# A change to a kernel

A Trainium2 kernel in raw Bass. Each change is traced through the code before it is run; then its result is given, and at the end why.

## The inputs

From the reference program:

~~~python
kernel_name = 'mk_vit_tower_d2_tok_img768_r4_ec25e6'
~~~

The reference program's inputs, by name, type and shape:

~~~text
x: float32 [16, 3, 96, 96]
L0_tok_ln1_g: float32 [768]
L0_tok_ln1_b: float32 [768]
L0_tok_W: float32 [768, 192]
L0_tok_b: float32 [192]
L0_tok_ln2_g: float32 [192]
L0_tok_ln2_b: float32 [192]
L0_tok_cls_token: float32 [192]
L0_tok_pos_embed: float32 [1, 37, 192]
L0_attn_log_slope: float32 [12]
L0_attn_Wq: float32 [192, 192]
L0_attn_Wk: float32 [192, 192]
L0_attn_Wv: float32 [192, 192]
L0_attn_Wo: float32 [192, 192]
L0_attn_Wg1: float32 [192, 16]
L0_attn_Wg2: float32 [16, 192]
L0_attn_ln_w: float32 [192]
L0_attn_ln_b: float32 [192]
L0_ffn_norm1_w: float32 [192]
L0_ffn_w_qkv: float32 [192, 1152]
L0_ffn_w_out: float32 [768, 192]
L0_ffn_norm2_w: float32 [192]
L0_ffn_w_router: float32 [192, 16]
L0_ffn_w_gate_up: float32 [16, 192, 768]
L0_ffn_w_down: float32 [16, 384, 192]
L1_attn_w_qkv: float32 [576, 192]
L1_attn_g_qkv: float32 [192]
L1_attn_w_proj: float32 [192, 192]
L1_attn_g_proj: float32 [192]
L1_ffn_gate_weight: float32 [8, 192]
L1_ffn_gate_bias: float32 [8]
L1_ffn_w1: float32 [8, 128, 192]
L1_ffn_w2: float32 [8, 192, 128]
L1_ffn_w3: float32 [8, 128, 192]
L1_ffn_sw1: float32 [128, 192]
L1_ffn_sw2: float32 [192, 128]
L1_ffn_sw3: float32 [128, 192]
~~~

## The kernel

This version passes the check below. Parts that the changes do not touch are left out, as marked.

~~~python
from contextlib import ExitStack
import numpy as np
import concourse.bass as bass
from concourse import mybir
ALU = mybir.AluOpType
ACT = mybir.ActivationFunctionType
AX = mybir.AxisListType
F32 = mybir.dt.float32
BF16 = mybir.dt.bfloat16
U32 = mybir.dt.uint32
IMAGES = 16
PATCHES = 36
SEQ = PATCHES + 1
PER_TILE = 3
ROWS = PER_TILE * SEQ
TILES = -(-IMAGES // PER_TILE)
GROUP = 3
GROUPS = TILES // GROUP
COLS = GROUP * ROWS
TOKENS = IMAGES * SEQ
E = 192
KH = E // 2
# ... lines 23 to 29 left out
EXPERTS0, FF0 = 16, 384
EXPERTS1, FF1 = 8, 128
MASKED = -1e30
MAGIC = 1.5 * 2.0 ** 23
RING = 4
BLOCK = 128
ASSIGNED = 2 * TOKENS
BLOCKS = (ASSIGNED + EXPERTS0 * (BLOCK - 1)) // BLOCK
# ... lines 38 to 48 stand in the diff
    CONST_AT[_name] = (_at, _width)
    _at += _width
CONST_WIDTH = _at
LN_PATCH, LN_EMBED, LN_H0, LN_DECAY, LN_H1, RMS_GQA, RMS_MOE, LN_H2, RMS_TERN, RMS_PROJ, LN_H3 = range(11)
NORMS = 11
EPS = {n: 1e-6 if n in (RMS_GQA, RMS_MOE) else 1e-5 for n in range(NORMS)}
def live_cols(g):
    return min(COLS, TOKENS - g * COLS)
# ... lines 57 to 63 left out
def vit_tower(nc, consts, patches, w_patch, ln1_gb, rows_e, pos_rows, cls_rows, slopes, wqk1, wvo1, wg1, wg2,
              norm_cols, wqk2, wv2, wout2, wrouter0, w_gate_up, w_down, w_tern, g_tern, w_gate1, gate_bias,
              w13, w2, out):
    with ExitStack() as ctx:
        S = Semaphores(nc, ctx)
# ... lines 69 to 76 stand in the diff
        wqk1_sb = sb("wqk1_sb", [KH, 2, 2, 3, 128])
        wvo1_sb = sb("wvo1_sb", [KH, 2, 2, E])
        wg1_sb = sb("wg1_sb", [KH, 2, 16])
        wg2_sb = sb("wg2_sb", [16, E])
        ncol_sb = sb("norm_cols_sb", [KH, 2, 2])
# ... lines 82 to 90 left out
        def const(name, rows=128):
            at, width = CONST_AT[name]
            return c_sb[0:rows, at:at + width]
# ... lines 94 to 98 left out
        ones = sb("ones", [128, 128])
# ... lines 100 to 102 left out
        tern_abs = sb("tern_abs", [KH, 2])
# ... lines 104 to 107 left out
        area_c = sb("area_c", [128, 8 * TILES * ROWS])
        area_d = sb("area_d", [128, 12 * COLS])
        def part(area, at, rows, pattern, **sizes):
            n = 1
            for size in sizes.values():
                n *= size
            return area[0:rows, at:at + n].rearrange(f"rows ({pattern}) -> rows {pattern}", **sizes)
# ... lines 115 to 127 left out
        xn = sb("xn", [ROWS, TILES, E])
# ... lines 129 to 150 left out
        hh = z0
        m_t = x_t
        lg = sb("lg", [ROWS, TILES, EXPERTS0])
# ... lines 154 to 160 stand in the diff
        hot_bf = sb("hot_bf", [ROWS, TILES, EXPERTS0], BF16)
        over = sb("over", [ROWS, EXPERTS0, MORE])
        share = sb("share", [ROWS, 4, EXPERTS0])
        slot_f = sb("slot_f", [ROWS, 2, TILES, 1])
        slot_u = sb("slot_u", [ROWS, 2, TILES], U32)
        over_f = sb("over_f", [1, OVERFLOW, EXPERTS0])
        over_n = sb("over_n", [1, OVERFLOW])
        over_u = sb("over_u", [1, OVERFLOW], U32)
        used_u = sb("used_u", [1, 1], U32)
        pair_w = sb("pair_w", [ROWS, 2, TILES])
# ... lines 171 to 182 stand in the diff
        amax = sb("amax", [ROWS, TILES, 4])
        q_int = sb("q_int", [ROWS, TILES, E], BF16)
        q_int_t = area_d[0:KH, 4 * COLS:6 * COLS].bitcast(BF16).rearrange("p (c n) -> p c n", c=2)
        qa = y0
        qb = z0
        diag = part(area_d, 6 * COLS + TILES * HEADS * (HD1 + 1), ROWS, "s n", s=2, n=ROWS)
        dq = area_d[:, 0:TILES * ROWS]
# ... lines 190 to 196 stand in the diff
        def tile_cols(t):
            return slice(t * ROWS, (t + 1) * ROWS)
        def group_tiles(g):
            return range(g * GROUP, (g + 1) * GROUP)
        def gt(g):
            return slice(g * GROUP, (g + 1) * GROUP)
        def gcols(g, n=COLS):
            return slice(g * COLS, g * COLS + n)
        def on_tiles(ap, n=GROUP):
            return ap.unsqueeze(1).to_broadcast([ap.shape[0], n, ap.shape[1]])
        def along(ap, n):
            return ap.unsqueeze(2).to_broadcast([ap.shape[0], ap.shape[1], n])
        slot_of = {}
        ring = {"uses": 0, "freed": [[] for _ in range(RING)]}
        def take(pe, key, *freed_by):
            n = ring["uses"] % RING
            for s, value in ring["freed"][n]:
                pe.wait_ge(S[s], value)
            ring["freed"][n] = list(freed_by)
            ring["uses"] += 1
            slot_of[key] = psum[n]
            return psum[n]
        def nth(norm, g):
            return GROUPS * norm + g + 1
        def late_needed(engine):
            used = engine.value_load(used_u[0:1, 0:1], min_val=0, max_val=OVERFLOW)
            return used > len(STAGES["first"]) - EXPERTS0
        block = ctx.enter_context(nc.Block())
        @block.tensor
        def _(pe):
            mm, tr = nc.tensor.matmul, nc.tensor.transpose
            def rows_to_columns(src, g, key, ready, *freed_by):
                slot = take(pe, key, *freed_by)
                for c in range(2):
                    for i, t in enumerate(group_tiles(g)):
                        last = tr(slot[0:KH, c, i * ROWS:(i + 1) * ROWS], src[:, t, c * KH:(c + 1) * KH],
                                  ident[0:ROWS, 0:ROWS])
                last.then_inc(S[ready], 1)
# ... lines 235 to 263 left out
            for g in range(GROUPS):
                pe.wait_ge(S["x_normed"], g + 1)
# ... lines 266 to 320 left out
            for g in range(GROUPS):
                pe.wait_ge(S["x_normed"], 2 + g + 1)
# ... lines 323 to 369 left out
            def attend2(t):
# ... lines 371 to 373 left out
                for p in range(HEADS):
                    kv = p // 4
                    at = (p % 6) * (HD2 + 1)
# ... lines 377 to 401 left out
            for g in range(GROUPS):
                pe.wait_ge(S["o2_t_act"], 3 * g + 3)
                pe.wait_ge(S["o2_t_dve"], 3 * g + 2)
                slot = take(pe, ("attn2", g), ("hh_ready", g + 1))
                for i, t in enumerate(group_tiles(g)):
                    for c in range(6):
                        last = mm(by_tile(slot)[:, i, :], o2_t[:, c, tile_cols(t)], wout2_sb[:, c, :],
                                  start=(c == 0), stop=(c == 5))
# ... lines 410 to 416 stand in the diff
            def feed_up(n, w, sub, columns):
                for part in range(2):
                    slot = take(pe, ("ff", n, part), ("ff_silu" if part == 0 else "ff_hidden", n + 1))
# ... lines 420 to 423 left out
                    last.then_inc(S["ff_up"], 1)
            def feed_down(n, down, pieces, hidden_after):
                for g in range(GROUPS):
                    slot = take(pe, ("down", n, g), ("ff_added", GROUPS * n + g + 1))
                    pe.wait_ge(S["ff_hidden"], hidden_after)
                    for i, t in enumerate(group_tiles(g)):
                        rows = min(ROWS, TOKENS - t * ROWS)
# ... lines 431 to 433 left out
                    last.then_inc(S["ff_down"], 1)
            pe.wait_ge(S["hot_ready"], 1)
            slot = take(pe, "ranks", ("slots_ready", 1))
            for t in range(TILES + 1):
                at = slot[0:ROWS, 0, t * EXPERTS0:(t + 1) * EXPERTS0]
                for u in range(min(t + 1, TILES)):
                    rows = min(ROWS, TOKENS - u * ROWS)
# ... lines 441 to 446 stand in the diff
                    pe.wait_ge(S[f"{when}_in{n % XB}"], 16 * (n // XB + 1))
                    slot = take(pe, (when, "turned", n), (f"{when}_columns", n + 1))
                    for c in range(2):
                        last = tr(slot[0:KH, 0, c * BLOCK:(c + 1) * BLOCK], xb[:, n % XB, c * KH:(c + 1) * KH], ident)
                    last.then_inc(S[f"{when}_turned"], 1)
                def block_up(n):
                    pe.wait_ge(S[f"{when}_columns"], n + 1)
                    pe.wait_ge(S[f"{when}_up_loaded{n % UP_SLOTS}"], 16 * (n // UP_SLOTS + 1))
                    slot = take(pe, (when, "up", n), (f"{when}_hidden", n + 1))
                    for gate_or_up in range(2):
                        for m in range(FF0 // 128):
                            at = gate_or_up * FF0 + m * 128
                            for c in range(2):
                                last = mm(slot[:, gate_or_up, m * BLOCK:(m + 1) * BLOCK],
                                          wgu_sb[:, n % UP_SLOTS, c, at:at + 128], xb_t[:, n % 2, c, :],
                                          start=(c == 0), stop=(c == 1))
                        last.then_inc(S[f"{when}_up"], 1)
                def block_down(n):
                    pe.wait_ge(S[f"{when}_hidden"], n + 1)
                    pe.wait_ge(S[f"{when}_down_loaded{n % DOWN_SLOTS}"], 16 * (n // DOWN_SLOTS + 1))
                    slot = take(pe, (when, "down", n), (f"{when}_out", n + 1))
                    for c in range(3):
                        last = mm(slot[:, 0, 0:E], hid_t[:, n % 2, c, :], wdn_sb[:, n % DOWN_SLOTS, c, :],
                                  start=(c == 0), stop=(c == 2))
                    last.then_inc(S[f"{when}_down"], 1)
                turn_block(0)
                for n in range(len(blocks) + 1):
                    if n + 1 < len(blocks):
                        turn_block(n + 1)
                    if n < len(blocks):
                        block_up(n)
                    if n >= 1:
                        block_down(n - 1)
                pe.wait_ge(S[f"{when}_out"], len(blocks))
                ring["freed"] = [[] for _ in range(RING)]
            pe.wait_ge(S["slots_ready"], 1)
            late = late_needed(pe)
# ... lines 484 to 492 stand in the diff
                view = slot[:].bitcast(BF16)
                for c in range(2):
                    for i, t in enumerate(group_tiles(g)):
                        last = tr(view[0:KH, c, i * 112:i * 112 + ROWS], q_int[:, t, c * KH:(c + 1) * KH],
# ... lines 497 to 507 left out
            for g in range(GROUPS):
                pe.wait_ge(S["ints_t_ready"], g + 1)
                for m in range(3):
                    slot = take(pe, ("qk3", g, m), ("qk3_scaled", 3 * g + m + 1))
                    for b in range(2):
                        for c in range(2):
                            at = b * 384 + m * 128
# ... lines 515 to 559 left out
            for g in range(GROUPS):
                pe.wait_ge(S["x_normed"], 6 + g + 1)
# ... lines 562 to 573 left out
        def _(sp):
            def load(dst, src, sem):
                sp.dma_start(dst, src).then_inc(S[sem], 16)
# ... lines 577 to 590 left out
            load(wqk2_sb[:], wqk2.rearrange("(c p) m n -> p c m n", p=KH), "w_attn2_loaded")
            load(wv2_sb[:], wv2.rearrange("(c p) n -> p c n", p=KH), "w_attn2_loaded")
            load(wout2_sb[:], wout2.rearrange("(c p) n -> p c n", p=128), "w_attn2_loaded")
            load(wr0_sb[:], wrouter0.rearrange("(c p) n -> p c n", p=KH), "w_attn2_loaded")
            load(wt_sb[:], w_tern.rearrange("(c p) n -> p c n", p=KH), "w_tern_loaded")
# ... lines 596 to 607 stand in the diff
                if n < len(STAGES[when]):
                    if n >= UP_SLOTS:
                        sp.wait_ge(S[f"{when}_up"], 2 * (n - UP_SLOTS + 1))
                    load(wgu_sb[:, n % UP_SLOTS], w_gate_up[expert_of(STAGES[when][n])].rearrange("(c p) n -> p c n", p=KH),
                         f"{when}_up_loaded{n % UP_SLOTS}")
            def load_down(when, n):
                if n < len(STAGES[when]):
                    if n >= DOWN_SLOTS:
                        sp.wait_ge(S[f"{when}_down"], n - DOWN_SLOTS + 1)
                    load(wdn_sb[:, n % DOWN_SLOTS], w_down[expert_of(STAGES[when][n])].rearrange("(c p) n -> p c n", p=128),
                         f"{when}_down_loaded{n % DOWN_SLOTS}")
            def load_block(when, n):
                if n >= len(STAGES[when]):
# ... lines 621 to 626 stand in the diff
                for n in range(UP_SLOTS):
                    load_up(when, n)
                    load_down(when, n)
# ... lines 630 to 644 stand in the diff
            late = late_needed(sp)
# ... lines 646 to 655 stand in the diff
            for t in range(TILES):
                rows = min(ROWS, TOKENS - t * ROWS)
                sp.wait_ge(S["ff_added"], GROUPS * (EXPERTS1 + 1) - (GROUPS - 1 - t // GROUP))
                sp.dma_start(out[t * ROWS:t * ROWS + rows, :], h[3][0:rows, t, :]).then_inc(S["stored"], 16)
            sp.wait_ge(S["stored"], 16 * TILES)
        @block.gpsimd
        def _(pool):
            def power(norm, g):
# ... lines 664 to 670 stand in the diff
            nc.gpsimd.memset(v2[:, :, :, HD2:HD2 + 1], 1.0).then_inc(S["pool_consts"], 1)
            pool.wait_ge(S["pool_consts"], 1)
            power(LN_PATCH, 0)
# ... lines 674 to 681 left out
            nc.gpsimd.tensor_tensor(add_rows[:], add_rows[:], pos_sb[:], ALU.add).then_inc(S["embed_rows"], 1)
            pool.wait_ge(S["embed_rows"], 2)
            nc.gpsimd.tensor_tensor(add_rows[:], add_rows[:], cls_sb[:], ALU.add).then_inc(S["embed_rows"], 1)
            nc.gpsimd.tensor_copy(causal_bf[:], const("causal", ROWS))
            nc.gpsimd.tensor_copy(block_bf[:], const("block", ROWS))
            nc.gpsimd.tensor_copy(before_bf[:], const("before"))
            nc.gpsimd.tensor_copy(ident_bf[:], ident).then_inc(S["masks_made"], 1)
            for norm in (LN_EMBED, LN_H0, LN_DECAY, LN_H1):
                for g in range(GROUPS):
                    power(norm, g)
                    if norm == LN_H0:
                        pool.wait_ge(S["h0_ready"], g + 1)
                        nc.gpsimd.tensor_tensor(h[1][:, gt(g), :], h[0][:, gt(g), :], on_tiles(re_sb[:, 4, :]),
                                                ALU.add).then_inc(S["h0_shifted"], 1)
# ... lines 696 to 710 left out
            for g in range(GROUPS):
                power(RMS_MOE, g)
                pool.wait_ge(S["hh_ready"], g + 1)
                nc.gpsimd.tensor_tensor(h[2][:, gt(g), :], h[1][:, gt(g), :], hh[:, gt(g), :],
                                        ALU.add).then_inc(S["h2_base"], 1)
            pool.wait_ge(S["slots_cleared"], 16)
            pool.wait_ge(S["slots_ready"], 1)
            for t in range(TILES):
                rows = min(ROWS, TOKENS - t * ROWS)
# ... lines 720 to 738 stand in the diff
        @block.scalar
        def _(act):
            fn = nc.scalar.activation
# ... lines 742 to 753 left out
            def columns(key, turned, n, g, dst, ready, scale=1.0):
                act.wait_ge(S[turned], n)
                fn(dst[:, :, gcols(g)], slot_of[key][0:KH, :, 0:COLS], ACT.Copy, scale=scale).then_inc(S[ready], 1)
            for g in range(GROUPS):
                columns(("x0_t", g), "x_turned", g + 1, g, x_t, "x_t_ready")
            for g in range(GROUPS):
                for m in range(3):
                    act.wait_ge(S["qk1_done"], 3 * g + m + 1)
                    fn(qk1[:, :, m, gcols(g)], slot_of[("qk1", g, m)][:, :, 0:COLS], ACT.Silu).then_inc(S["qk1_silu"], 1)
                act.wait_ge(S["v1_done"], g + 1)
                fn(v1[:, gt(g), :], by_tile(slot_of[("v1", g)]), ACT.Silu).then_inc(S["v1_silu"], 1)
                act.wait_ge(S["gate1_done"], g + 1)
                fn(gate1[:, gt(g), :], by_tile(slot_of[("gate1", g)]), ACT.Tanh, scale=0.5).then_inc(S["gate1_tanh"], 1)
# ... lines 767 to 769 left out
            for g in range(GROUPS):
                act.wait_ge(S["x_turned"], 2 + g + 1)
# ... lines 772 to 790 left out
            def exps(n, unit, heads, src, scale):
# ... lines 792 to 794 left out
                for i in range(heads):
                    at = (8 if heads == 4 else 6) * unit + i
# ... lines 797 to 818 left out
            for g in range(GROUPS):
                act.wait_ge(S["x_turned"], 4 + g + 1)
# ... lines 821 to 823 left out
                last.then_inc(S["m_t_ready"], 1)
            act.wait_ge(S["top0_ready"], 1)
            fn(pair_w[:, 1, :], rt[0][:, :, 0], ACT.Exp).then_inc(S["router_exp"], 1)
            def run_blocks(when):
                blocks = STAGES[when]
                def block_columns(n):
                    act.wait_ge(S[f"{when}_turned"], n + 1)
                    if n >= 2:
                        act.wait_ge(S[f"{when}_up"], 2 * (n - 1))
                    for c in range(2):
                        last = fn(xb_t[:, n % 2, c, :], slot_of[(when, "turned", n)][0:KH, 0, c * BLOCK:(c + 1) * BLOCK],
                                  ACT.Copy, scale=ncol_sb[:, c, 1:2])
                    last.then_inc(S[f"{when}_columns"], 1)
                block_columns(0)
                for n in range(len(blocks)):
                    if n + 1 < len(blocks):
                        block_columns(n + 1)
                    act.wait_ge(S[f"{when}_up"], 2 * n + 1)
                    if n >= 2:
                        act.wait_ge(S[f"{when}_hidden"], n - 1)
                    fn(sb_silu[:, n % 2, :], slot_of[(when, "up", n)][:, 0, 0:3 * BLOCK],
                       ACT.Silu).then_inc(S[f"{when}_silu"], 1)
            act.wait_ge(S["slots_ready"], 1)
            late = late_needed(act)
# ... lines 848 to 850 left out
            def silu(n):
                act.wait_ge(S["ff_up"], 2 * n + 1)
                if n >= 2:
                    act.wait_ge(S["ff_hidden"], n - 1)
# ... lines 855 to 857 left out
                last.then_inc(S["ff_silu"], 1)
# ... lines 859 to 865 left out
            for g in range(GROUPS):
                int_columns(g, g)
                act.wait_ge(S["dq_done"], 3 * g + 3)
                fn(dq[:, gcols(g)], slot_of[("dq", g)][:, 0, 0:COLS], ACT.Copy).then_inc(S["dq_ready"], 1)
# ... lines 870 to 887 left out
        def _(dve):
            v = nc.vector
            link = {"n": 0}
            def after(ins):
                link["n"] += 1
                ins.then_inc(S["dve_step"], 1)
                dve.wait_ge(S["dve_step"], link["n"])
            def statistics(norm, g, src, square=False, pieces=1):
# ... lines 896 to 903 left out
                if square:
                    after(v.tensor_tensor(vt[:, norm, gt(g)], mv[:, norm, gt(g), 0], mv[:, norm, gt(g), 0], ALU.mult))
                    v.scalar_tensor_tensor(ve[:, norm, gt(g)], vt[:, norm, gt(g)], EPS[norm], mv[:, norm, gt(g), 1],
                                           ALU.add, ALU.add).then_inc(S["norm_var"], 1)
                else:
                    v.tensor_scalar(ve[:, norm, gt(g)], mv[:, norm, gt(g), 1], EPS[norm], None,
                                    ALU.add).then_inc(S["norm_var"], 1)
            def second_moment(norm, of, g):
# ... lines 912 to 914 left out
                v.tensor_scalar(ve[:, norm, gt(g)], vt[:, norm, gt(g)], EPS[norm], None,
                                ALU.add).then_inc(S["norm_var"], 1)
            def normalise(norm, g, dst, src, centre=True):
                dve.wait_ge(S["norm_rstd"], nth(norm, g))
                for i, t in enumerate(group_tiles(g)):
                    r = rstd[:, norm, t:t + 1]
                    if centre:
                        last = v.tensor_scalar(dst[:, i, :], src[:, i, :], mv[:, norm, t, 0:1], r, ALU.subtract, ALU.mult)
                    else:
                        last = v.tensor_scalar(dst[:, i, :], src[:, i, :], r, None, ALU.mult)
                return last
            for g in range(GROUPS):
                dve.wait_ge(S[f"patch_loaded{g}"], 16 * GROUP)
                statistics(LN_PATCH, g, patch_x[:, gt(g), :], pieces=2)
            for g in range(GROUPS):
                normalise(LN_PATCH, g, patch_x[:, gt(g), :], patch_x[:, gt(g), :]).then_inc(S["patch_normed"], 1)
# ... lines 931 to 935 left out
            for g in range(GROUPS):
                for u in range(PCH // 2):
                    c = 2 * u
                    dve.wait_ge(S["patch_turned"], 3 * g + u + 1)
                    v.tensor_scalar(patch_t[:, c, gcols(g)], slot_of[("patch_t", g, u)][:, 0, 0:COLS],
                                    ln1_sb[:, 0, c:c + 1], ln1_sb[:, 1, c:c + 1], ALU.mult,
                                    ALU.add).then_inc(S["patch_t_dve"], 1)
            dve.wait_ge(S["rows_loaded"], 48)
            for g in range(GROUPS):
                dve.wait_ge(S["embed_done"], g + 1)
                v.tensor_tensor(y0[:, gt(g), :], by_tile(slot_of[("embed", g)]), on_tiles(re_sb[:, 0, :]),
                                ALU.add).then_inc(S["embed_biased"], 1)
# ... lines 948 to 950 left out
            for g in range(GROUPS):
                after(normalise(LN_EMBED, g, z0[:, gt(g), :], y0[:, gt(g), :]))
                after(v.tensor_tensor(z0[:, gt(g), :], z0[:, gt(g), :], on_tiles(gm_rows[:]), ALU.mult))
                v.tensor_tensor(h[0][:, gt(g), :], z0[:, gt(g), :], on_tiles(add_rows[:]),
                                ALU.add).then_inc(S["h0_ready"], 1)
                dve.wait_ge(S["h0_ready"], g + 1)
                statistics(LN_H0, g, h[0][:, gt(g), :])
            for g in range(GROUPS):
                normalise(LN_H0, g, xn[:, gt(g), :], h[0][:, gt(g), :]).then_inc(S["x_normed"], 1)
            for g in range(GROUPS):
                dve.wait_ge(S["g1_done"], g + 1)
                v.tensor_copy(g1_t[:, gcols(g)], slot_of[("g1", g)][0:16, 0, 0:COLS]).then_inc(S["g1_copied"], 1)
            dve.wait_ge(S["decay_ready"], 1)
            for g in range(GROUPS):
# ... lines 965 to 975 left out
                v.scalar_tensor_tensor(o_rows[:, gt(g), :], gate1[:, gt(g), :], 1.0, by_tile(slot_of[("decay_out", g)]),
                                       ALU.add, ALU.mult).then_inc(S["o1_gated"], 1)
# ... lines 978 to 980 left out
            for g in range(GROUPS):
# ... lines 982 to 986 left out
                v.tensor_tensor(h[1][:, gt(g), :], h[1][:, gt(g), :], z0[:, gt(g), :], ALU.add).then_inc(S["h1_ready"], 1)
# ... lines 988 to 992 left out
            for g in range(GROUPS):
                normalise(RMS_GQA, g, xn[:, gt(g), :], x2[:, gt(g), :], centre=False).then_inc(S["x_normed"], 1)
            sin = const("sin").rearrange("p (a s) -> p a s", a=2)
            for g in range(GROUPS):
                for u in range(4):
# ... lines 998 to 1007 left out
                    v.tensor_tensor(qk2[:, 2 * u:2 * u + 2, gcols(g)], rsin[:, n % 2], rcos[:, n % 2],
                                    ALU.add).then_inc(S["qk2_rotated"], 1)
            def negative_max(n, unit, views, scale):
                dve.wait_ge(S["score_done"], 2 * n + unit + 1)
                src, banks, per = views
                at = 8 * unit if per != 3 else 6 * unit
                dst = nmax[:, n % TILES, at:at + banks * per].rearrange("p (b i) -> p b i", b=banks)
# ... lines 1015 to 1025 left out
            def scaled2(t):
# ... lines 1027 to 1030 left out
                v.tensor_tensor(o2[:, t, :].rearrange("p (b i d) -> p b i d", b=2, d=HD2), src[:, :, :, 0:HD2],
                                rs.unsqueeze(3).to_broadcast([ROWS, 2, 6, HD2]), ALU.mult).then_inc(S["o2_scaled"], 1)
# ... lines 1033 to 1047 left out
            for g in range(GROUPS):
                dve.wait_ge(S["attn2_done"], g + 1)
                v.tensor_tensor(hh[:, gt(g), :], by_tile(slot_of[("attn2", g)]), x2[:, gt(g), :],
                                ALU.add).then_inc(S["hh_ready"], 1)
# ... lines 1052 to 1058 stand in the diff
            dve.wait_ge(S["logits0_copied"], 2)
            for t in range(TILES):
                last = v.max(top[:, t, :], lg[:, t, :])
            after(last)
# ... lines 1063 to 1070 left out
            v.tensor_tensor(hot_bf[:], hot[:, 0], hot[:, 1], ALU.add).then_inc(S["hot_ready"], 1)
            v.tensor_tensor(rt[0][:, :, 0:1], top[:, :, 1:2], top[:, :, 0:1], ALU.subtract).then_inc(S["top0_ready"], 1)
# ... lines 1073 to 1088 left out
            v.scalar_tensor_tensor(rt[2][:], rank, float(BLOCK), on_tiles(share[:, 3, :], TILES), ALU.is_ge, ALU.mult)
            after(v.tensor_tensor(rt[3][:], rank, on_tiles(const("own_slot", ROWS), TILES), ALU.add))
            after(v.tensor_tensor(rt[2][:], rt[2][:], rt[3][:], ALU.add))
            for k in range(2):
                last = v.tensor_tensor(hot[:, k], hot[:, k], rt[2][:], ALU.mult)
# ... lines 1094 to 1150 stand in the diff
                v.tensor_reduce(tern_abs[:, n:n + 1], wt_sb[:, :, cols], AX.XY, ALU.add,
                                apply_absolute_value=True).then_inc(S["tern_summed"], 1)
            dve.wait_ge(S["tern_sum_done"], 1)
            for n, count in enumerate((3 * E * E, E * E)):
                last = v.tensor_scalar(tern_mean[:, n:n + 1], slot_of["tern_sum"][:, 0, n:n + 1], 1.0 / count, 1e-5,
                                       ALU.mult, ALU.max)
            last.then_inc(S["tern_mean_ready"], 1)
            dve.wait_ge(S["tern_mean_ready"], 1)
            after(v.reciprocal(tern_scale[:], tern_mean[:]))
            for n, cols in enumerate((slice(0, 5 * E), slice(5 * E, 6 * E))):
                last = v.tensor_scalar(tern_f[:, :, cols], wt_sb[:, :, cols], tern_scale[0:KH, n:n + 1], MAGIC,
                                       ALU.mult, ALU.add)
# ... lines 1163 to 1168 stand in the diff
                after(v.tensor_reduce(amax[:, gt(g), 0:1], qa[:, gt(g), :], AX.X, ALU.max, apply_absolute_value=True))
                after(v.tensor_scalar(amax[:, gt(g), 1:2], amax[:, gt(g), 0:1], 1e-5, 1.0 / 127.0, ALU.max, ALU.mult))
                after(v.reciprocal(amax[:, gt(g), 2:3], amax[:, gt(g), 1:2]))
                last = v.tensor_scalar(amax[:, gt(g), 3:4], amax[:, gt(g), 1:2], tern_mean[0:ROWS, k:k + 1], None,
                                       ALU.mult)
                for t in group_tiles(g):
                    last = v.tensor_scalar(qb[:, t, :], qa[:, t, :], amax[:, t, 2:3], 127.0, ALU.mult, ALU.min)
                after(last)
# ... lines 1177 to 1182 stand in the diff
                after(normalise(LN_H2, g, x3[:, gt(g), :], h[2][:, gt(g), :]))
            for g in range(GROUPS):
                after(normalise(RMS_TERN, g, x3[:, gt(g), :], x3[:, gt(g), :], centre=False))
                quantise(g, g, x3[:, gt(g), :], 0)
                for t in group_tiles(g):
# ... lines 1188 to 1205 left out
            def scaled3(t):
# ... lines 1207 to 1209 left out
                v.tensor_tensor(o3[:, t, :].rearrange("p (i d) -> p i d", d=HD1), src[:, :, 0:HD1],
                                along(rsum[:, t, :], HD1), ALU.mult).then_inc(S["o3_scaled"], 1)
# ... lines 1212 to 1237 left out
            for g in range(GROUPS):
                normalise(LN_H3, g, xn[:, gt(g), :], h[3][:, gt(g), :]).then_inc(S["x_normed"], 1)
# ... lines 1240 to 1262 left out
            v.tensor_tensor(rt[1][:, :, 0:8], rt[0][:, :, 0:8], rt[4][:, :, 0:8], ALU.mult)
            after(v.tensor_scalar(rt[5][:, :, 0:8], rt[4][:, :, 0:8], -MASKED, MASKED, ALU.mult, ALU.add))
            after(v.tensor_tensor(rt[1][:, :, 0:8], rt[1][:, :, 0:8], rt[5][:, :, 0:8], ALU.add))
            two_largest(rt[1][:], 8, rt[2][:, :, 0:8])
            after(v.tensor_tensor(rt[4][:, :, 0:8], rt[2][:, :, 0:8], score, ALU.mult))
# ... lines 1268 to 1274 stand in the diff
                    hidden(n, n % 2, 0)
                if n >= 1:
                    if n >= 2:
                        dve.wait_ge(S["ff_added"], GROUPS * (n - 1))
# ... lines 1279 to 1282 left out
def constants():
    c = np.zeros((128, CONST_WIDTH), np.float32)
    def put(name, value):
        at, width = CONST_AT[name]
        c[:value.shape[0], at:at + width] = value.reshape(value.shape[0], width)
# ... lines 1288 to 1298 left out
    put("before", np.triu(np.ones((128, 128)), 1))
    e = np.arange(EXPERTS0)
    put("is_one", np.ones((128, EXPERTS0)))
    put("own_slot", np.broadcast_to(BLOCK * e, (128, EXPERTS0)))
# ... lines 1303 to 1308 stand in the diff
    sign = np.where(n % 2 == 0, -1.0, 1.0)[:, None]
    share = np.array([HD2 ** -0.5, 1.0])[None, :, None]
    put("cos", np.cos(angle)[:, None, :] * share)
    put("sin", (sign * np.sin(angle))[:, None, :] * share)
# ... lines 1313 to 1369 left out
        args.append(nc.dram_tensor(name, value.shape, mybir.dt.from_np(value.dtype), kind="ExternalInput").ap())
# ... lines 1371 to 1374 left out
~~~

## The check

Each version is built for the chip and then run in the instruction-level simulator with its race detector on. The run must end, and the outputs must be finite and agree with the reference within bounds. A version can fail by a data race, a semaphore race, a deadlock, NaN or inf, wrong values, a read of memory that it has not written, or a refusal by the build. The simulator fills memory that was never written with NaN and refuses most reads of bytes that still belong to an earlier tile.

## Change 1, to the kernel above

~~~diff
--- before.py
+++ after.py
@@ -38,11 +38,12 @@
 OVERFLOW = BLOCKS - EXPERTS0
 MORE = -(-TOKENS // BLOCK) - 1
 SLOTS = BLOCKS * BLOCK
+ROUTED = E + 2
 STAGES = {"first": range(EXPERTS0 + 3), "late": range(EXPERTS0 + 3, BLOCKS)}
 CONST_PARTS = (("ident", 128), ("swap", 128), ("causal", ROWS), ("block", ROWS), ("ahead", ROWS),
                ("keep", ROWS), ("is_patch", 1), ("iota", EXPERTS0), ("cos", 2 * SEQ), ("sin", 2 * SEQ),
                ("before", 128), ("is_one", EXPERTS0), ("own_slot", EXPERTS0), ("over_slot", EXPERTS0), ("steps", MORE),
-               ("block_no", OVERFLOW))
+               ("block_no", OVERFLOW), ("token", TILES), ("slot", BLOCKS), ("spare", BLOCKS))
 CONST_AT = {}
 _at = 0
 for _name, _width in CONST_PARTS:
@@ -69,8 +70,8 @@
         def sb(name, shape, dt=F32):
             return ctx.enter_context(nc.sbuf_tensor(name, shape, dt))
         c_sb = sb("consts_sb", [128, CONST_WIDTH])
-        xs_dram = nc.dram_tensor("xs_dram", (SLOTS, E), F32, kind="Internal").ap()
-        ys_dram = nc.dram_tensor("ys_dram", (SLOTS, E), F32, kind="Internal").ap()
+        xs_dram = nc.dram_tensor("xs_dram", (SLOTS, ROUTED), F32, kind="Internal").ap()
+        ys_dram = nc.dram_tensor("ys_dram", (2 * TOKENS + SLOTS, E), F32, kind="Internal").ap()
         ln1_sb = sb("ln1_gb_sb", [128, 2, PCH])
         re_sb = sb("rows_e_sb", [ROWS, 5, E])
         slope_sb = sb("slope_sb", [ROWS, HEADS])
@@ -154,7 +155,8 @@
         top = sb("top", [ROWS, TILES, 8])
         top_i = sb("top_i", [ROWS, TILES, 8], U32)
         top_f = sb("top_f", [ROWS, TILES, 2])
-        zeros = sb("zeros", [128, E])
+        blank = sb("blank", [128, ROUTED])
+        dest_f = sb("dest_f", [128, 2, 2])
         before_bf = sb("before_bf", [128, 128], BF16)
         ones_bf = sb("ones_bf", [128, 128], BF16)
         hot = sb("hot", [ROWS, 2, TILES, EXPERTS0])
@@ -171,12 +173,14 @@
         rt = [sb(f"rt{n}", [ROWS, TILES, EXPERTS0]) for n in range(6)]
         rden = sb("rden", [ROWS, TILES, 2])
         XB, YB = 3, 3
-        xb = part(area_c, 0, 128, "s n", s=XB, n=E)
-        xb_t = part(area_c, XB * E, KH, "s c n", s=2, c=2, n=BLOCK)
-        sb_silu = part(area_c, XB * E + 512, 128, "s n", s=2, n=FF0)
-        hid_t = part(area_c, XB * E + 512 + 4 * FF0, 128, "s c n", s=2, c=3, n=BLOCK)
-        yb = part(area_c, XB * E + 512 + 6 * FF0, 128, "s n", s=YB, n=E)
+        xb = part(area_c, 0, 128, "s n", s=XB, n=ROUTED)
+        xb_t = part(area_c, XB * ROUTED, KH, "s c n", s=2, c=2, n=BLOCK)
+        sb_silu = part(area_c, XB * ROUTED + 512, 128, "s n", s=2, n=FF0)
+        hid_t = part(area_c, XB * ROUTED + 512 + 2 * FF0, 128, "s c n", s=2, c=3, n=BLOCK)
+        yb = part(area_c, XB * ROUTED + 512 + 4 * FF0, 128, "s n", s=YB, n=E)
+        dest_u = part(area_c, XB * ROUTED + 512 + 4 * FF0 + YB * E, 128, "s n", s=YB, n=1).bitcast(U32)
         yg = part(area_d, 0, ROWS, "k t n", k=2, t=TILES, n=E)
+        xr = part(area_d, 2 * TILES * E, ROWS, "t n", t=TILES, n=ROUTED)
         silu_buf = part(area_c, 0, 128, "s n", s=2, n=TOKENS)
         hid = part(area_c, 2 * TOKENS, 128, "s c n", s=2, c=3, n=TOKENS)
         x3 = xn
@@ -190,7 +194,7 @@
         qk3 = qk1
         v3 = part(area_d, 6 * COLS, ROWS, "t h n", t=TILES, h=HEADS, n=HD1 + 1)
         o3 = o_rows
-        comb1 = sb("comb1", [ROWS, TILES, EXPERTS1])
+        comb1 = rt[5][:, :, 0:EXPERTS1]
         psum = [ctx.enter_context(nc.psum_tensor(f"slot{n}", [128, 2, 512], F32)) for n in range(RING)]
         def by_tile(slot, width=E, rows=ROWS):
             return slot[:].rearrange("p b (s x) -> p (b s) x", s=2)[0:rows, 0:GROUP, 0:width]
@@ -410,7 +414,7 @@
                 last.then_inc(S["attn2_done"], 1)
             for g in range(GROUPS):
                 pe.wait_ge(S["x_normed"], 4 + g + 1)
-                rows_to_columns(xn, g, ("m_t", g), "x_turned", ("m_t_ready", g + 1))
+                rows_to_columns(xr, g, ("m_t", g), "x_turned", ("m_t_ready", g + 1))
             for g in range(GROUPS):
                 pe.wait_ge(S["m_t_ready"], g + 1)
                 project_rows(m_t, wr0_sb, g, ("logits0", g), "logits0_done", ("logits0_copied", g + 1))
@@ -441,6 +445,9 @@
                     last = mm(at, (before_bf if u == t else ones_bf)[0:rows, 0:ROWS], hot_bf[0:rows, u, :],
                               start=(u == 0), stop=(u == min(t, TILES - 1)))
             last.then_inc(S["ranks_done"], 1)
+            pe.wait_ge(S["tern_summed"], 2)
+            slot = take(pe, "tern_sum", ("tern_mean_ready", 1))
+            mm(slot[:, 0, 0:2], ones[0:KH, :], tern_abs[:], start=True, stop=True).then_inc(S["tern_sum_done"], 1)
             def run_blocks(when):
                 blocks = STAGES[when]
                 def turn_block(n):
@@ -484,9 +491,6 @@
             run_blocks("first")
             with pe.If(late):
                 run_blocks("late")
-            pe.wait_ge(S["tern_summed"], 2)
-            slot = take(pe, "tern_sum", ("tern_mean_ready", 1))
-            mm(slot[:, 0, 0:2], ones[0:KH, :], tern_abs[:], start=True, stop=True).then_inc(S["tern_sum_done"], 1)
             def turn_ints(g, n):
                 pe.wait_ge(S["quantised"], n + 1)
                 slot = take(pe, ("ints_t", n), ("ints_t_ready", n + 1))
@@ -596,12 +600,9 @@
             load(gt_sb[:], g_tern.unsqueeze(0).to_broadcast([ROWS, 2, E]), "g_tern_loaded")
             load(wr1_sb[:], w_gate1.rearrange("(c p) n -> p c n", p=KH), "w_ff1_loaded")
             load(gb_sb[:], gate_bias.unsqueeze(0).to_broadcast([ROWS, EXPERTS1]), "w_ff1_loaded")
-            sp.wait_ge(S["zeros_made"], 1)
+            sp.wait_ge(S["blank_made"], 1)
             sp.dma_start(xs_dram.rearrange("(b p) n -> p b n", p=BLOCK),
-                         zeros[:].unsqueeze(1).to_broadcast([128, BLOCKS, E])).then_inc(S["slots_cleared"], 16)
-            late = STAGES["late"]
-            sp.dma_start(ys_dram[late[0] * BLOCK:].rearrange("(b p) n -> p b n", p=BLOCK),
-                         zeros[:].unsqueeze(1).to_broadcast([128, len(late), E])).then_inc(S["late_cleared"], 16)
+                         blank[:].unsqueeze(1).to_broadcast([128, BLOCKS, ROUTED])).then_inc(S["slots_cleared"], 16)
             def expert_of(b):
                 return b if b < EXPERTS0 else overflow_expert[b - EXPERTS0]
             def load_up(when, n):
@@ -621,6 +622,7 @@
                     return
                 if n >= XB:
                     sp.wait_ge(S[f"{when}_turned"], n - XB + 1)
+                    sp.wait_ge(S[f"{when}_dest"], n - XB + 1)
                 b = STAGES[when][n]
                 load(xb[:, n % XB, :], xs_dram[b * BLOCK:(b + 1) * BLOCK, :], f"{when}_in{n % XB}")
             def first_weights(when):
@@ -630,15 +632,10 @@
             def stream_blocks(when):
                 for n in range(XB):
                     load_block(when, n)
-                for n in range(len(STAGES[when]) + 1):
+                for n in range(len(STAGES[when])):
                     load_block(when, n + XB)
                     load_up(when, n + UP_SLOTS)
                     load_down(when, n + UP_SLOTS)
-                    if n >= 1:
-                        b = STAGES[when][n - 1]
-                        sp.wait_ge(S[f"{when}_out"], n)
-                        sp.dma_start(ys_dram[b * BLOCK:(b + 1) * BLOCK, :], yb[:, (n - 1) % YB, :]).then_inc(
-                            S[f"{when}_stored{(n - 1) % YB}"], 16)
             sp.wait_ge(S["attended"], TILES)
             first_weights("first")
             sp.wait_ge(S["slots_ready"], 1)
@@ -646,10 +643,23 @@
             overflow_expert = [sp.value_load(over_u[0:1, n:n + 1], min_val=0, max_val=EXPERTS0 - 1) for n in range(OVERFLOW)]
             sp.wait_ge(S["tokens_out"], 16 * 2 * TILES)
             stream_blocks("first")
+            for n in range(YB):
+                sp.wait_ge(S[f"first_stored{n}"], 16 * len(STAGES["first"][n::YB]))
             with sp.If(late):
-                sp.wait_ge(S["late_cleared"], 16)
                 first_weights("late")
                 stream_blocks("late")
+                for n in range(YB):
+                    sp.wait_ge(S[f"late_stored{n}"], 16 * len(STAGES["late"][n::YB]))
+            for g in range(GROUPS):
+                whole = [t for t in group_tiles(g) if (t + 1) * ROWS <= TOKENS]
+                for k in range(2):
+                    at = k * TOKENS + whole[0] * ROWS
+                    load(yg[:, k, whole[0]:whole[-1] + 1, :],
+                         ys_dram[at:at + len(whole) * ROWS, :].rearrange("(t p) n -> p t n", p=ROWS), f"tokens_back{g}")
+                    if len(whole) < GROUP:
+                        rows = TOKENS - (whole[-1] + 1) * ROWS
+                        load(yg[0:rows, k, whole[-1] + 1, :], ys_dram[(k + 1) * TOKENS - rows:(k + 1) * TOKENS, :],
+                             f"tokens_back{g}")
             for c in range(2):
                 load(w13_sb[:, c], w13.rearrange("e (c p) n -> c p e n", p=KH)[c], "w_ff1_loaded")
             load(w2_sb[:], w2.rearrange("e p n -> p e n"), "w_ff1_loaded")
@@ -664,7 +674,8 @@
                 pool.wait_ge(S["norm_var"], nth(norm, g))
                 nc.gpsimd.tensor_tensor(rstd[:, norm, gt(g)], ve[:, norm, gt(g)], half_neg[:, gt(g)],
                                         ALU.pow).then_inc(S["norm_rstd"], 1)
-            nc.gpsimd.memset(zeros[:], 0.0).then_inc(S["zeros_made"], 1)
+            nc.gpsimd.memset(blank[:, 0:E + 1], 0.0)
+            nc.gpsimd.memset(blank[:, E + 1:ROUTED], -1.0).then_inc(S["blank_made"], 1)
             nc.gpsimd.memset(ones_bf[:], 1.0)
             nc.gpsimd.memset(half_neg[:], -0.5)
             nc.gpsimd.memset(ones[:], 1.0)
@@ -720,19 +731,17 @@
                 for k in range(2):
                     nc.gpsimd.indirect_dma_start(
                         xs_dram, bass.IndirectOffsetOnAxis(ap=slot_u[0:rows, k, t:t + 1], axis=0),
-                        xn[0:rows, t, :], None).then_inc(S["tokens_out"], 16)
-            for n in range(YB):
-                pool.wait_ge(S[f"first_stored{n}"], 16 * len(STAGES["first"][n::YB]))
-            pool.wait_ge(S["late_cleared"], 16)
-            with pool.If(late_needed(pool)):
-                for n in range(YB):
-                    pool.wait_ge(S[f"late_stored{n}"], 16 * len(STAGES["late"][n::YB]))
-            for t in range(TILES):
-                rows = min(ROWS, TOKENS - t * ROWS)
-                for k in range(2):
+                        xr[0:rows, t, :], None).then_inc(S["tokens_out"], 16)
+            def send_blocks(when):
+                for n in range(len(STAGES[when])):
+                    pool.wait_ge(S[f"{when}_out"], n + 1)
                     nc.gpsimd.indirect_dma_start(
-                        yg[0:rows, k, t, :], None, ys_dram,
-                        bass.IndirectOffsetOnAxis(ap=slot_u[0:rows, k, t:t + 1], axis=0)).then_inc(S[f"tokens_back{t}"], 16)
+                        ys_dram, bass.IndirectOffsetOnAxis(ap=dest_u[:, n % YB, :], axis=0),
+                        yb[:, n % YB, :], None).then_inc(S[f"{when}_stored{n % YB}"], 16)
+            late = late_needed(pool)
+            send_blocks("first")
+            with pool.If(late):
+                send_blocks("late")
             for norm in (LN_H2, RMS_TERN, RMS_PROJ, LN_H3):
                 for g in range(GROUPS):
                     power(norm, g)
@@ -1052,7 +1061,8 @@
                 dve.wait_ge(S["hh_ready"], g + 1)
                 statistics(RMS_MOE, g, hh[:, gt(g), :], square=True)
             for g in range(GROUPS):
-                normalise(RMS_MOE, g, xn[:, gt(g), :], hh[:, gt(g), :], centre=False).then_inc(S["x_normed"], 1)
+                normalise(RMS_MOE, g, xr[:, gt(g), 0:E], hh[:, gt(g), :], centre=False).then_inc(S["x_normed"], 1)
+            v.tensor_copy(xr[:, :, E], const("token", ROWS))
             for g in range(GROUPS):
                 dve.wait_ge(S["logits0_done"], g + 1)
                 v.tensor_copy(lg[:, gt(g), :], by_tile(slot_of[("logits0", g)], EXPERTS0)).then_inc(S["logits0_copied"], 1)
@@ -1094,57 +1104,12 @@
             after(last)
             after(v.tensor_reduce(slot_f[:].rearrange("p k t o -> p (k t) o"), hot[:].rearrange("p k t e -> p (k t) e"),
                                   AX.X, ALU.add))
+            v.tensor_copy(xr[:, :, E + 1], slot_f[:, 1, :, 0])
             v.tensor_copy(slot_u[:], slot_f[:, :, :, 0]).then_inc(S["slots_ready"], 1)
             dve.wait_ge(S["router_exp"], 1)
             after(v.tensor_scalar(rden[:, :, 0], pair_w[:, 1, :], 1.0, None, ALU.add))
             after(v.reciprocal(pair_w[:, 0, :], rden[:, :, 0]))
             after(v.tensor_tensor(pair_w[:, 1, :], pair_w[:, 1, :], pair_w[:, 0, :], ALU.mult))
-            def run_blocks(when):
-                blocks = STAGES[when]
-                for n in range(len(blocks) + 1):
-                    if n < len(blocks):
-                        dve.wait_ge(S[f"{when}_up"], 2 * n + 2)
-                        dve.wait_ge(S[f"{when}_silu"], n + 1)
-                        if n >= 2:
-                            dve.wait_ge(S[f"{when}_down"], n - 1)
-                        v.tensor_tensor(hid_t[:, n % 2].rearrange("p c n -> p (c n)"), sb_silu[:, n % 2, :],
-                                        slot_of[(when, "up", n)][:, 1, 0:3 * BLOCK], ALU.mult).then_inc(S[f"{when}_hidden"], 1)
-                    if n >= 1:
-                        dve.wait_ge(S[f"{when}_down"], n)
-                        if n > YB:
-                            dve.wait_ge(S[f"{when}_stored{(n - 1) % YB}"], 16 * ((n - 1) // YB))
-                        v.tensor_copy(yb[:, (n - 1) % YB, :], slot_of[(when, "down", n - 1)][:, 0, 0:E]).then_inc(
-                            S[f"{when}_out"], 1)
-            dve.wait_ge(S["slots_ready"], 1)
-            late = late_needed(dve)
-            run_blocks("first")
-            with dve.If(late):
-                for n in range(YB):
-                    dve.wait_ge(S[f"first_stored{n}"], 16 * len(STAGES["first"][n::YB]))
-                run_blocks("late")
-            dve.wait_ge(S["h2_base"], 2)
-            for t in range(TILES):
-                rows = min(ROWS, TOKENS - t * ROWS)
-                dve.wait_ge(S[f"tokens_back{t}"], 32)
-                for k in range(2):
-                    after(v.scalar_tensor_tensor(h[2][0:rows, t, :], yg[0:rows, k, t, :], pair_w[0:rows, k, t:t + 1],
-                                                 h[2][0:rows, t, :], ALU.mult, ALU.add))
-            def hidden(n, buffer, piece):
-                dve.wait_ge(S["ff_silu"], n + 1)
-                dve.wait_ge(S["ff_up"], 2 * n + 2)
-                for g in range(GROUPS):
-                    cols = gcols(g, live_cols(g))
-                    last = v.tensor_tensor(hid[:, buffer, piece, cols], silu_buf[:, n % 2, cols],
-                                           slot_of[("ff", n, 1)][:, g, 0:live_cols(g)], ALU.mult)
-                last.then_inc(S["ff_hidden"], 1)
-            def add_expert(n, dst, weight):
-                for g in range(GROUPS):
-                    dve.wait_ge(S["ff_down"], GROUPS * n + g + 1)
-                    for i, t in enumerate(group_tiles(g)):
-                        rows = min(ROWS, TOKENS - t * ROWS)
-                        last = v.scalar_tensor_tensor(dst[0:rows, t, :], by_tile(slot_of[("down", n, g)], rows=rows)[:, i, :],
-                                                      weight(t, rows), dst[0:rows, t, :], ALU.mult, ALU.add)
-                    last.then_inc(S["ff_added"], 1)
             dve.wait_ge(S["w_tern_loaded"], 16)
             dve.wait_ge(S["g_tern_loaded"], 16)
             for n, cols in enumerate((slice(0, 5 * E), slice(5 * E, 6 * E))):
@@ -1163,6 +1128,56 @@
             after(last)
             after(v.tensor_scalar(tern_f[:], tern_f[:], MAGIC, 1.0, ALU.subtract, ALU.min))
             v.tensor_scalar(tern[:], tern_f[:], -1.0, None, ALU.max).then_inc(S["tern_ready"], 1)
+            def run_blocks(when):
+                blocks = STAGES[when]
+                def destinations(n):
+                    b = blocks[n]
+                    dve.wait_ge(S[f"{when}_in{n % XB}"], 16 * (n // XB + 1))
+                    if n >= YB:
+                        dve.wait_ge(S[f"{when}_stored{n % YB}"], 16 * (n // YB))
+                    second = xb[:, n % XB, E + 1:E + 2]
+                    f = dest_f[:, n % 2]
+                    v.tensor_scalar(f[:, 0:1], second, const("slot")[:, b:b + 1], float(TOKENS), ALU.is_equal, ALU.mult)
+                    after(v.tensor_scalar(f[:, 1:2], second, 0.0, const("spare")[:, b:b + 1], ALU.is_lt, ALU.mult))
+                    v.scalar_tensor_tensor(dest_u[:, n % YB, :], f[:, 0:1], xb[:, n % XB, E:E + 1], f[:, 1:2],
+                                           ALU.add, ALU.add).then_inc(S[f"{when}_dest"], 1)
+                for n in range(len(blocks) + 1):
+                    if n < len(blocks):
+                        destinations(n)
+                        dve.wait_ge(S[f"{when}_up"], 2 * n + 2)
+                        dve.wait_ge(S[f"{when}_silu"], n + 1)
+                        if n >= 2:
+                            dve.wait_ge(S[f"{when}_down"], n - 1)
+                        v.tensor_tensor(hid_t[:, n % 2].rearrange("p c n -> p (c n)"), sb_silu[:, n % 2, :],
+                                        slot_of[(when, "up", n)][:, 1, 0:3 * BLOCK], ALU.mult).then_inc(S[f"{when}_hidden"], 1)
+                    if n >= 1:
+                        dve.wait_ge(S[f"{when}_down"], n)
+                        v.tensor_copy(yb[:, (n - 1) % YB, :], slot_of[(when, "down", n - 1)][:, 0, 0:E]).then_inc(
+                            S[f"{when}_out"], 1)
+            dve.wait_ge(S["slots_ready"], 1)
+            late = late_needed(dve)
+            run_blocks("first")
+            with dve.If(late):
+                for n in range(YB):
+                    dve.wait_ge(S[f"first_stored{n}"], 16 * len(STAGES["first"][n::YB]))
+                run_blocks("late")
+            dve.wait_ge(S["h2_base"], 2)
+            def hidden(n, buffer, piece):
+                dve.wait_ge(S["ff_silu"], n + 1)
+                dve.wait_ge(S["ff_up"], 2 * n + 2)
+                for g in range(GROUPS):
+                    cols = gcols(g, live_cols(g))
+                    last = v.tensor_tensor(hid[:, buffer, piece, cols], silu_buf[:, n % 2, cols],
+                                           slot_of[("ff", n, 1)][:, g, 0:live_cols(g)], ALU.mult)
+                last.then_inc(S["ff_hidden"], 1)
+            def add_expert(n, dst, weight):
+                for g in range(GROUPS):
+                    dve.wait_ge(S["ff_down"], GROUPS * n + g + 1)
+                    for i, t in enumerate(group_tiles(g)):
+                        rows = min(ROWS, TOKENS - t * ROWS)
+                        last = v.scalar_tensor_tensor(dst[0:rows, t, :], by_tile(slot_of[("down", n, g)], rows=rows)[:, i, :],
+                                                      weight(t, rows), dst[0:rows, t, :], ALU.mult, ALU.add)
+                    last.then_inc(S["ff_added"], 1)
             def quantise(g, n, src, gain):
                 k = n // 2
                 after(v.tensor_tensor(qa[:, gt(g), :], src, on_tiles(gt_sb[:, gain, :]), ALU.mult))
@@ -1177,6 +1192,13 @@
                 after(v.tensor_scalar(qb[:, gt(g), :], qb[:, gt(g), :], -128.0, MAGIC, ALU.max, ALU.add))
                 v.tensor_scalar(q_int[:, gt(g), :], qb[:, gt(g), :], MAGIC, None, ALU.subtract).then_inc(S["quantised"], 1)
             for g in range(GROUPS):
+                dve.wait_ge(S[f"tokens_back{g}"], 32 if g == 0 else 64)
+                for k in range(2):
+                    for t in group_tiles(g):
+                        rows = min(ROWS, TOKENS - t * ROWS)
+                        last = v.scalar_tensor_tensor(h[2][0:rows, t, :], yg[0:rows, k, t, :], pair_w[0:rows, k, t:t + 1],
+                                                      h[2][0:rows, t, :], ALU.mult, ALU.add)
+                    after(last)
                 statistics(LN_H2, g, h[2][:, gt(g), :])
             for g in range(GROUPS):
                 second_moment(RMS_TERN, LN_H2, g)
@@ -1268,7 +1290,7 @@
             after(v.tensor_reduce(rden[:, :, 0:1], rt[4][:, :, 0:8], AX.X, ALU.add))
             after(v.tensor_scalar(rden[:, :, 0:1], rden[:, :, 0:1], 1e-6, None, ALU.add))
             after(v.reciprocal(rden[:, :, 1:2], rden[:, :, 0:1]))
-            after(v.tensor_tensor(comb1[:], rt[4][:, :, 0:8], along(rden[:, :, 1], 8), ALU.mult))
+            after(v.tensor_tensor(comb1, rt[4][:, :, 0:8], along(rden[:, :, 1], 8), ALU.mult))
             for n in range(EXPERTS1 + 2):
                 k = n
                 if n <= EXPERTS1:
@@ -1303,6 +1325,10 @@
     put("over_slot", np.broadcast_to(BLOCK * (EXPERTS0 - 1 - e), (128, EXPERTS0)))
     put("steps", np.broadcast_to(BLOCK * (1 + np.arange(MORE)), (128, MORE)))
     put("block_no", np.broadcast_to(np.arange(OVERFLOW), (128, OVERFLOW)))
+    put("token", ROWS * np.arange(TILES)[None, :] + n[:, None])
+    slots = BLOCK * np.arange(BLOCKS)[None, :] + n[:, None]
+    put("slot", slots)
+    put("spare", 2 * TOKENS + slots)
     put("iota", np.broadcast_to(np.arange(EXPERTS0, dtype=np.float32), (128, EXPERTS0)))
     inverse = (1.0 / np.float32(10000.0) ** (np.arange(0, HD2, 2, dtype=np.float32) / np.float32(HD2))).astype(np.float32)
     angle = np.arange(SEQ, dtype=np.float32)[None, :] * inverse[(n % HD2) // 2][:, None]
~~~

### Trace

1. Hunks, in the diff's order.
   - `ROUTED = 194`. The constants `token`, `slot` and `spare` add 6 + 25 + 25 columns.
   - `xs_dram` becomes (3200, 194) and `ys_dram` (4384, 192).
   - `zeros` becomes `blank` [128, 194]; `dest_f` is new.
   - `area_c` is laid out again with `dest_u`; `xr` is placed in `area_d`.
   - `comb1` becomes a view of `rt[5]`.
   - PE transposes `xr`, and the `tern_sum` matmul moves ahead of the blocks.
   - SP clears only `xs_dram`, waits on `{when}_dest`, no longer stores blocks, and loads `yg` by plain DMA on `tokens_back{g}`.
   - Pool fills `blank`, scatters `xr`, and scatters each `yb` to `ys_dram`.
   - DVE writes two routing columns, runs the ternary work before the blocks, computes `dest_u`, and combines per group.
   - `constants()` fills the three new entries.

2. Numbers: ROWS 111, TILES 6, TOKENS 592, BLOCKS = 3216 // 128 = 25, OVERFLOW 9. The first stage has 19 blocks, the late one 6.

3. Does the new `area_c` layout overlap itself? `xb` is 0..582, `xb_t` 582..1094, `sb_silu` 1094..1862, `hid_t` 1862..2630, `yb` 2630..3206 and `dest_u` 3206..3209. The area has 8·6·111 = 5328 words and the old layout reached 3968. No overlap.

4. In `area_d`, `yg` is 0..2304 and `xr` 2304..3468, of 3996. Earlier occupants are in left-out lines. DVE writes `xr` only after both `hh_ready` waits, and each `hh_ready` follows `attn2_done`, so the PE reads issued before it are over. Later occupants (`v3`, `diag`, `q_int_t`, `dq`) belong to the ternary attention. `quantise` follows the combine of both groups in DVE order, and the scatters out of `xr` finished before any block was loaded (`tokens_out` 192).

5. Who writes the 194 columns of `xr` before the scatter? `normalise` fills 0:192, `v.tensor_copy(xr[:, :, E], const("token", ROWS))` fills 192, and `v.tensor_copy(xr[:, :, E + 1], slot_f[:, 1, :, 0])` fills 193 after the `after(...)` on `slot_f`. The `slot_u` copy behind it on the same engine increments `slots_ready`, for which Pool waits. The Trainium skill's PSUM page calls the VectorE queue strict FIFO, so that later completion covers the two copies. The transposes read only columns 0:192.

6. `blank`: two memsets, with the increment on the second. The GPSIMD page warns that cores run ahead of each other, but an instruction's completion needs all eight cores, and each core takes its instructions in turn, so `blank_made` covers both. An empty slot then holds token 0 and second −1. Pool scatters after `slots_cleared` 16, so the clear cannot land on top of tokens.

7. Are the destinations right? With `second` in column 193, `f0 = (second == slot) * 592` and `f1 = (second < 0) * (1184 + slot)`. A first choice goes to `token`, a second choice to `592 + token`, an empty slot to `1184 + slot`. The last index is 1184 + 3199 = 4383, inside 4384 rows. All are exact in fp32 and no index repeats, which the Trainium skill's DMA page requires within one scatter. `n` is defined in left-out lines, but `angle` already uses it as a vector over partitions.

8. Are the operands legal? `second`, the `[128, 1]` constants and `f` are fp32, in SBUF, from partition 0. `dest_u` has a U32 output, the same conversion as `slot_u`. The final add reads both halves of `f`; `after` waits on the second write, and the first is ahead of it in the same FIFO.

9. Reuse of `xb`: `load_block(3)` waits `turned` 1 and `dest` 1, so both readers of block 0 are done. `load_block(18)` waits 16 of each. `first_in0` cannot reach 32 before DVE has passed its wait for 16, since `dest` comes after that wait. No semaphore race.

10. Reuse of `dest_u` and `yb`: `destinations(3)` waits `first_stored0` 16, and `destinations(18)` waits 96, six stores. The removed `n > YB` wait before the `yb` copy is covered, because `destinations(n - 1)` waited for the same count one iteration earlier. Only one store per slot is in flight, as Pool sends block 3 after `out` 4, which follows that wait.

11. Can it lock? At step n SP needs `dest` for block n. DVE reaches it after `hidden(n - 1)` and `out(n - 2)`, whose blocks were loaded at earlier SP steps. `stored(n - 3)` needs `out(n - 3)`, given in iteration n − 2, and Pool has nothing else to do then. `load_down` waiting on a recent `down` needs turns up to n + 1, loaded at step n − 2. The slot counts of the weights are left out, but those waits are unchanged. No cycle appears.

12. `tern_sum`: DVE raises `tern_summed` after `slots_ready`, which needs `ranks_done`; PE issues that first, then waits. Taking the visible order m_t 0, m_t 1, logits 0, logits 1, ranks, `tern_sum` gets the bank pair freed by `m_t_ready` 2. The third turned block reuses it after `tern_mean_ready`, which DVE gives before `run_blocks`. No cycle. The weights were loaded by SP before its first wait shown.

13. Does the earlier ternary work write memory that is still live? The allocation of `tern_f`, `tern` and `wt_sb` is in left-out lines. No printed line places them in `area_c` or over `xr`, so nothing follows from them.

14. Late stage: SP and DVE both wait for first-stage store totals 16·7, 16·6, 16·6, so `xb`, `yb` and `dest_u` are free. Pool's `late_needed` follows `slots_ready`. When the branch is skipped, late blocks hold only empty slots, so none of rows 0..1183 is missing.

15. Reading back: group 0 loads rows k·592 to k·592 + 333. Group 1 loads tiles 3 and 4, rows 333..555 of each half, then 37 rows of tile 5. The counts are 2·16 = 32 and 4·16 = 64, as DVE waits. SP has waited for all stores, so every row read was written and landed. Removing the clearing of late `ys_dram` rows leaves no unwritten read.

16. Combine: for each k, three writes to `h[2]`, then `after(last)`; the k = 1 reads follow k = 0 completion, and `statistics` follows k = 1. `h2_base` 2 is awaited before. Pool's `power(LN_H2, 0)` may now start before group 1 is combined, but it touches only `ve`, `half_neg` and `rstd`.

17. `comb1` over `rt[5]`: the mask value in `rt[5]` is read by the add to `rt[1]`, behind `after`, before `comb1` is written. No later printed line writes `rt[5]`. The sizes of the SBUF tensors grow by 224 + 8 + 16 − 192 = 56 bytes per partition; the total cannot be formed.

18. No fault was found on the printed lines. The riskiest new access is the per-block scatter through `dest_u` while DVE refills its slots; `dve.wait_ge(S[f"{when}_stored{n % YB}"], 16 * (n // YB))` closes it. What remains is the unseen placement of the ternary buffers and the SBUF total. The forecast is a pass.

Verdict before the run: it passes the check (chance of passing: 82 in 100).

### Result

The version deadlocked.

~~~text
DeadlockException: Deadlock detected!
simulate(): machine quiescent with 66 timeline(s) still parked — deadlock:
  core 0 I-1613: parked on SemWait { wait: SyncWait { sync_type: semaphore, id: 190, ant_name: Some("quantised"), wait_mode: sem_ge_imm, wait_value: Some(1), wait_reg: None }, receive_overhead_ns: 29 }
  core 0 I-2592: parked on SemWait { wait: SyncWait { sync_type: semaphore, id: 211, ant_name: Some("ff_added"), wait_mode: sem_ge_imm, wait_value: Some(17), wait_reg: None }, receive_over
~~~

## Trying a fix

The message shows I-1613 parked on `quantised` 1, which PE's `turn_ints` awaits, and I-2592 on `ff_added` 17, SP's wait before its first `out` store: 2 * 9 - 1. The rest is cut, DVE's own wait included. DVE should raise `quantised`. The change put an `after` into `destinations`. Its `link["n"]` advances at build time, so `run_blocks("late")` adds 6, yet `dve_step` gets those increments only if `dve.If(late)` is taken. Skipped, evidently here, it stays 6 short, and the combine's first `after(last)` waits for ever. The repair can order the two `f` writes before their reader without touching the shared count. A semaphore per stage counts from 0 inside its branch; balancing `dve_step` on the other path would need an extra branch. No other printed branch calls `after`.

~~~diff
--- before.py
+++ after.py
@@ -1139,5 +1139,7 @@
                     f = dest_f[:, n % 2]
                     v.tensor_scalar(f[:, 0:1], second, const("slot")[:, b:b + 1], float(TOKENS), ALU.is_equal, ALU.mult)
-                    after(v.tensor_scalar(f[:, 1:2], second, 0.0, const("spare")[:, b:b + 1], ALU.is_lt, ALU.mult))
+                    v.tensor_scalar(f[:, 1:2], second, 0.0, const("spare")[:, b:b + 1], ALU.is_lt,
+                                    ALU.mult).then_inc(S[f"{when}_split"], 1)
+                    dve.wait_ge(S[f"{when}_split"], n + 1)
                     v.scalar_tensor_tensor(dest_u[:, n % YB, :], f[:, 0:1], xb[:, n % XB, E:E + 1], f[:, 1:2],
                                            ALU.add, ALU.add).then_inc(S[f"{when}_dest"], 1)
~~~

`dve_step` and `link["n"]` now advance together whether or not the late blocks run, and `first_split` or `late_split` still waits for both halves of `f`. Two semaphores are added, but the change had dropped `late_cleared` and four of `tokens_back` against two for `dest`, so the total stays below the passing kernel's. The risk is a second fault behind the deadlock: the unseen placement of the ternary buffers, or wrong values in the combine, first completed now. Chance of passing: 82 in 100.

The patched version passed the check.

The run confirms that the shared count was the fault: the kernel now ends with values in bounds. It was not run on a chip. The patch cures it and keeps the whole change. The same wait stands in the same place, only on `first_split` or `late_split`, so no order is added and no overlap given up; the price is two semaphores. Another place is the skipped path of `dve.If(late)`, which could make up the six increments.

## Why change 1 failed

The deciding rule is in the code: `after` raises `link["n"]` while the program is being built, but the increment of `dve_step` happens only where the instruction runs. In the passing kernel the printed DVE `run_blocks` held no `after`, so the branch could not part the two counts.

A chip would hang too: the semaphore never reaches its value, and the Trainium skill's hang page lists unsatisfiable semaphore waits as a cause. With the late stage taken the count would match (not run).

The trace in hindsight. The fault slipped past step 14, though what it says of the data holds. It took up the skipped branch, "When the branch is skipped, late blocks hold only empty slots", and checked only the data, never a semaphore whose expected value is counted at build time.

Step 8 met the new call, "`after` waits on the second write". That holds wherever the call runs, but the step did not ask what the call adds to the Python count when the late stage is skipped. Step 16 relied on "`after(last)`" and assumed that `dve_step` keeps up, which it does not after a skipped branch. Step 18's list of what remains was too short for the same reason. Step 11's "No cycle appears" is true of the block pipeline, but this hang needs no cycle: missing increments are enough.

The other numbers hold on recount: `area_c` ends at 3209 words, the tensor sizes grow by 56 bytes, the largest index is 4383, and the `tokens_back` counts are 32 and 64. The two doubts of step 18, the placement of the ternary buffers and the SBUF total, did not stop the patched version from passing.

To carry over. When a call that counts its semaphore target in Python is moved or added inside a runtime `If`, compare that count with the increments made when the branch is skipped, at the first wait on the same semaphore after it.
